# A change to a kernel

A Trainium2 kernel in raw Bass. Each change is traced through the code before it is run; then its result is given, and at the end why.

## The inputs

From the reference program:

~~~python
kernel_name = 'mk_xattn_ffn_d1_seqx_r8_d6ad13'
~~~

The reference program's inputs, by name, type and shape:

~~~text
x: float32 [2, 512, 128]
ctx_1024: float32 [2, 77, 128]
mask_BxSxS2_if1: int32 [2, 512, 77]
L0_xattn_Wq: float32 [128, 128]
L0_xattn_bq: float32 [128]
L0_xattn_Wk: float32 [128, 128]
L0_xattn_bk: float32 [128]
L0_xattn_Wv: float32 [128, 128]
L0_xattn_bv: float32 [128]
L0_xattn_Wo: float32 [128, 128]
L0_xattn_bo: float32 [128]
L0_ffn_Wg: float32 [128, 8]
L0_ffn_W1: float32 [8, 128, 512]
L0_ffn_b1: float32 [8, 512]
L0_ffn_W2: float32 [8, 512, 128]
L0_ffn_b2: float32 [8, 128]
~~~

## The kernel

This version passes the check below. Parts that the changes do not touch are left out, as marked.

~~~python
import concourse.bass as bass
from concourse import mybir
from contextlib import ExitStack
BATCH, SEQ, EMB = 2, 512, 128
KEYS = 77
HEADS = 16
HEAD_DIM = EMB // HEADS
EXPERTS = 8
HIDDEN = 512
TOP_K = 2
TOKENS = BATCH * SEQ
CAPACITY = 2 * TOP_K * TOKENS // EXPERTS
P = 128
TILES = TOKENS // P
BATCH_TILES = SEQ // P
HALF = 512
HALVES = TOKENS // HALF
HT = HALF // P
GH = 32 // HEAD_DIM
GROUPS = HEADS // GH
GCOLS = GH * KEYS
FLAT = HEADS * KEYS
CHUNKS = -(-FLAT // P)
QUADS = [(0, 4), (4, 8), (8, CHUNKS)]
PAIRS = [(c, g) for c in range(CHUNKS) for g in range(GROUPS)
         if g * GCOLS < min((c + 1) * P, FLAT) and (g + 1) * GCOLS > c * P]
NP = len(PAIRS)
HCH = HIDDEN // P
STEPS = HALVES * HCH
RING = 4
AHEAD = 3
PAIR = 2 * STEPS
LN_EPS = 1e-5
GATE_EPS = 1e-9
BIG = 3.0e38
TE = TILES * EXPERTS
PAR_A = [("wk", EMB), ("ctx", BATCH * KEYS), ("wv", EMB), ("bk", 1), ("bq", 1)]
PAR_B = [("wq", EMB), ("wo", EMB), ("wg", EXPERTS), ("b1", EXPERTS * HCH)]
# ... lines 39 to 45 left out
def xattn_moe(nc, x, par_a, par_b, bias_v, bias_o, w1, w2, b2, const, out):
    f32, f32r, bf16 = mybir.dt.float32, mybir.dt.float32r, mybir.dt.bfloat16
    ALU, ACT, AX = mybir.AluOpType, mybir.ActivationFunctionType, mybir.AxisListType
    SCALE = float(HEAD_DIM) ** -0.5
    col_a, width_a = columns(PAR_A)
    col_b, width_b = columns(PAR_B)
    col_c, width_c = columns(CONST)
    ctx = ExitStack()
    with ctx:
        def sb(name, shape, dt=f32):
            return ctx.enter_context(nc.sbuf_tensor(name, shape, dt))
        def sems(names):
            return [ctx.enter_context(nc.semaphore(n)) for n in names.split()]
        pa = sb("pa", [P, width_a])
        pb = sb("pb", [P, width_b])
        cst = sb("cst", [P, width_c])
        def A(name):
            return pa[:, col_a[name][0]:col_a[name][1]]
        def B(name):
            return pb[:, col_b[name][0]:col_b[name][1]]
        def C(name):
            return cst[:, col_c[name][0]:col_c[name][1]]
        X = sb("X", [P, TILES, EMB])
        bv_all = sb("bv_all", [P, NP * 32])
        bo_all = sb("bo_all", [P, EMB])
        b2_diag = sb("b2_diag", [TE, TILES, EMB])
        neg_half = sb("neg_half", [P, TILES])
        Xb = sb("Xb", [P, TILES, EMB])
        X1 = sb("X1", [P, TILES, EMB])
# ... lines 75 to 77 left out
        xn = sb("xn", [P, TILES, EMB])
        xnT = sb("xnT", [P, TOKENS])
        q_hi = sb("q_hi", [P, TOKENS], f32r)
        q_lo = sb("q_lo", [P, TOKENS], f32r)
        kt_hi = sb("kt_hi", [P, BATCH, KEYS], f32r)
        kt_lo = sb("kt_lo", [P, BATCH, KEYS], f32r)
        kb_hi = sb("kb_hi", [P, BATCH, GCOLS], f32r)
        kb_lo = sb("kb_lo", [P, BATCH, GCOLS], f32r)
        ctx_rep = sb("ctx_rep", [P, BATCH, CHUNKS * P])
        v_sum = sb("v_sum", [P, NP * 32])
# ... lines 88 to 93 left out
        attnT = sb("attnT", [P, 2, P])
        stats2 = sb("stats2", [P, 2, 6])
        mv2 = sb("mv2", [P, 2, 2])
        ln2 = sb("ln2", [P, 2, 3])
        xn2 = sb("xn2", [P, 2, EMB])
        x2_hi = sb("x2_hi", [P, TOKENS], f32r)
# ... lines 100 to 111 stand in the diff
        r_pm = sb("r_pm", [P, 2, TE])
        r_pos = sb("r_pos", [P, 2, TILES])
        r_wm = sb("r_wm", [P, 2, TE])
        gate = sb("gate", [P, TE])
        gateT = sb("gateT", [TE, P])
        gate_all = sb("gate_all", [P, EXPERTS, TOKENS])
# ... lines 118 to 123 left out
        b1_pair = sb("b1_pair", [P, 2 * HCH])
        h_hi = sb("h_hi", [P, RING, HALF], f32r)
        h_lo = sb("h_lo", [P, RING, HALF], f32r)
# ... lines 127 to 130 left out
        score = ctx.enter_context(nc.psum_tensor("score", [P, GROUPS, 512], f32))
        bank = {i: ctx.enter_context(nc.psum_tensor(f"bank{i}", [P, 512], f32)) for i in range(4, 8)}
        turned_bank = [bank[4], bank[5]]
# ... lines 134 to 147 stand in the diff
            "stats_done moments_done rstd_done normed norm_turned norm_copied")
        q_projected, q_hi_done, q_done, bo_added, upper_set, wg_done = sems(
            "q_projected q_hi_done q_done bo_added upper_set wg_done")
        scored, max_done, shift_done, turned, exp_done = sems(
            "scored max_done shift_done turned exp_done")
        weighted, rec_done, attn_done, projected, x1_done = sems(
# ... lines 154 to 161 stand in the diff
        w2_loaded = sems("w2_loaded0 w2_loaded1")
        slot_ready, w_hi_done, w1_split, w2_split = sems("slot_ready w_hi_done w1_split w2_split")
        b1_here, up_done, gelu_done, h_hi_done, h_done, down_done = sems(
            "b1_here up_done gelu_done h_hi_done h_done down_done")
        y_stashed, stash_gated, stash_added, y_gated_done, y_added = sems(
            "y_stashed stash_gated stash_added y_gated_done y_added")
        final_done, result_done, stored = sems("final_done result_done stored")
        gate_rows = nc.dram_tensor("gate_rows", (EXPERTS, TOKENS), f32, kind="Internal").ap()
        x_v = x.rearrange("(t p) e -> p t e", p=P)
# ... lines 171 to 187 stand in the diff
                sp.dma_start(w2_raw[:, u, :].rearrange("p (c d) -> p c d", c=HCH),
                             w2_v[:, bass.ds(e, 1), :, :].rearrange("p a c d -> p (a c) d"))\
                    .then_inc(w2_loaded[u], 16)
            for e in range(2):
                load_expert(e, e)
            for e in range(2, 4):
# ... lines 194 to 205 stand in the diff
                    sp.wait_ge(w2_split, i * 2 + (u - 1))
                    load_expert(i * 2 + u, u)
            for s in range(HALVES):
                sp.wait_ge(result_done, s + 1)
                sp.dma_start(out_v[:, s * HT:(s + 1) * HT, :],
                             result[:, s * HT:(s + 1) * HT, :]).then_inc(stored, 16)
            sp.wait_ge(stored, 16 * HALVES)
        @block.gpsimd
        def _(pool):
            chain = [0]
            def link(ins):
                chain[0] += 1
                ins.then_inc(pool_chain, 1)
                pool.wait_ge(pool_chain, chain[0])
            nc.gpsimd.memset(neg_half[:], -0.5).then_inc(consts_set, 1)
            nc.gpsimd.memset(ctx_rep[:, :, FLAT:CHUNKS * P], 0.0).then_inc(zeros_set, 1)
# ... lines 222 to 240 stand in the diff
            pool.wait_ge(ld_bo, 16)
            pool.wait_ge(ld_x0, 16)
            pool.wait_ge(ld_x1, 16)
# ... lines 244 to 248 left out
            pool.wait_ge(ld_pb, 16)
# ... lines 250 to 252 left out
            def split(n, u, raw, hi, lo, loaded, level, signal):
# ... lines 254 to 257 left out
                pool.wait_ge(w_hi_done, n)
                nc.gpsimd.tensor_tensor(lo[:, u, :], raw[:, u, :], hi[:, u, :].bitcast(f32),
                                        ALU.subtract).then_inc(signal, 1)
# ... lines 261 to 270 stand in the diff
                nc.gpsimd.tensor_scalar(xn2[:, p, :], X1[:, t, :], ln2[:, p, 1:2], ln2[:, p, 2:3],
                                        ALU.add, ALU.mult).then_inc(xn2_done, 1)
            split(1, 0, w1_raw, w1_hi, w1_lo, w1_loaded, 16, w1_split)
# ... lines 274 to 298 left out
            last = 2 * EXPERTS - 2 * HALVES
            for m in range(2 * HALVES):
# ... lines 301 to 308 left out
                if m < HALVES:
                    pool.wait_ge(y_added, last - 3 * HALVES + m + 1)
                else:
                    pool.wait_ge(stash_added, m - HALVES + 1)
                half = y_sum[:, s * HALF:(s + 1) * HALF]
                nc.gpsimd.tensor_tensor(half, half, y_stash[:, m, :], ALU.add).then_inc(stash_added, 1)
            pool.wait_ge(stash_added, 2 * HALVES)
            for m in range(last, last + HALVES):
# ... lines 317 to 323 stand in the diff
            act.dma_start(b2_diag[:], b2).then_inc(ld_b2, 16)
            def copy_ctx(b):
                c = A("ctx")[:, b * KEYS:(b + 1) * KEYS]
# ... lines 327 to 352 stand in the diff
                    act.wait_ge(turned, u + 1)
                    if t >= 2 and j == 0:
                        act.wait_ge(weighted, t - 1)
                    nc.scalar.activation(probs[:, t % 2, c0 * P:c1 * P],
                                         turned_bank[u % 2][:, 0:(c1 - c0) * P], ACT.Exp,
# ... lines 358 to 372 stand in the diff
                nc.scalar.activation(score[:, r, :], score[:, r, :], ACT.Gelu,
                                     bias=b1_pair[:, u * HCH + c:u * HCH + c + 1]).then_inc(gelu_done, 1)
                act.wait_ge(gelu_done, n + 1)
# ... lines 376 to 392 stand in the diff
                    hidden(i * PAIR + j, j, False)
        @block.vector
        def _(dve):
            chain = [0]
            def link(ins):
                chain[0] += 1
                ins.then_inc(dve_chain, 1)
                dve.wait_ge(dve_chain, chain[0])
            def bc(ap, shape):
                return ap.broadcast_to(shape)
            def moments(s):
                dve.wait_ge(ld_x0 if s == 0 else ld_x1, 16)
                for t in range(s * HT, (s + 1) * HT):
                    nc.vector.bn_stats(stats[:, t, :], X[:, t, :]).then_inc(stats_done, 1)
# ... lines 407 to 409 left out
            def normalise(s):
                dve.wait_ge(rstd_done, s + 1)
# ... lines 412 to 430 stand in the diff
            nc.vector.tensor_scalar(kt_hi[:], kt, A("bk"), None, ALU.add).then_inc(kt_hi_done, 1)
# ... lines 432 to 445 stand in the diff
            def maximum(t, a):
                dve.wait_ge(scored, 2 * t + a + 1)
                nc.vector.tensor_reduce(
                    mx[:, t % 2, 2 * a * GH:2 * (a + 1) * GH].rearrange("p (g h) -> p g h", g=2),
                    pair_view(score[:, 2 * a:2 * a + 2, 0:GCOLS]), AX.X, ALU.max).then_inc(max_done, 1)
# ... lines 451 to 460 left out
            def reciprocal(t):
                dve.wait_ge(weighted, t + 1)
                nc.vector.reciprocal(rec[:, t % 2, :], out_bank[:, P:2 * P]).then_inc(rec_done, 1)
            def divide(t):
                dve.wait_ge(rec_done, t + 1)
                if t >= 2:
                    dve.wait_ge(projected, t - 1)
                nc.vector.tensor_tensor(attnT[:, t % 2, :], out_bank[:, 0:P], rec[:, t % 2, :], ALU.mult)\
                    .then_inc(attn_done, 1)
            def residual(t):
# ... lines 471 to 477 stand in the diff
                nc.vector.bn_stats(stats2[:, t % 2, :], X1[:, t, :]).then_inc(stats2_done, 1)
            def moments_of(t):
                dve.wait_ge(stats2_done, t + 1)
                if t >= 2:
                    dve.wait_ge(xn2_done, t - 1)
# ... lines 483 to 499 stand in the diff
                    residual(k - 3)
                if k < TILES:
                    shift(k, 1)
                if 0 <= k - 3 < TILES:
                    stats_of(k - 3)
                if 0 <= k - 4 < TILES:
                    low_x2(k - 4)
                if 0 <= k - 3 < TILES:
# ... lines 508 to 516 stand in the diff
                return ap.rearrange("p c (t e) -> p c t e", e=EXPERTS)
            def per_tile(ap):
                return bc(ap.unsqueeze(2), [P, TILES, EXPERTS])
            rank = bc(C("rank").unsqueeze(1), [P, TILES, EXPERTS])
            top, best, top2, best2, total, den = (r_top[:, j, :] for j in range(6))
            flat = "p c n -> p (c n)"
            def shift_logits():
                dve.wait_ge(logits_done, TILES)
                link(nc.vector.tensor_reduce(top, te(logits), AX.X, ALU.max))
                nc.vector.tensor_tensor(te(r_l[:]), te(logits), per_tile(top), ALU.subtract)\
                    .then_inc(logits_shifted, 1)
            def first_choice():
# ... lines 529 to 532 left out
            def second_choice():
                link(nc.vector.scalar_tensor_tensor(out=r_b[:], in0=r_m[:, 0, :], scalar=-BIG,
                                                    in1=logits, op0=ALU.mult, op1=ALU.add))
                link(nc.vector.tensor_reduce(top2, te(r_b[:]), AX.X, ALU.max))
                link(nc.vector.tensor_tensor(te(r_a[:]), te(r_b[:]), per_tile(top2), ALU.is_equal))
                link(nc.vector.tensor_tensor(te(r_a[:]), te(r_a[:]), rank, ALU.mult))
# ... lines 539 to 551 stand in the diff
                link(nc.vector.tensor_tensor(den, r_g[:, 0, :], r_g[:, 1, :], ALU.add))
                link(nc.vector.tensor_scalar(den, den, GATE_EPS, None, ALU.add))
                link(nc.vector.reciprocal(den, den))
                link(nc.vector.tensor_tensor(r_g[:], r_g[:], bc(den.unsqueeze(1), [P, 2, TILES]), ALU.mult))
            def drop_beyond_capacity():
                dve.wait_ge(placed, 1)
                link(nc.vector.tensor_tensor(r_pm[:].rearrange(flat), place, r_m[:].rearrange(flat), ALU.mult))
                link(nc.vector.tensor_reduce(r_pos[:], cte(r_pm[:]), AX.X, ALU.add))
                link(nc.vector.tensor_scalar(r_pos[:], r_pos[:], float(CAPACITY), None, ALU.is_lt))
                link(nc.vector.tensor_tensor(r_g[:], r_g[:], r_pos[:], ALU.mult))
# ... lines 562 to 571 stand in the diff
            def gated(m, e, s, first):
                dve.wait_ge(down_done, m * HCH + HCH)
                if not first:
                    dve.wait_ge(y_added, m - (2 * HALVES + 1))
                nc.vector.tensor_tensor(
# ... lines 577 to 587 stand in the diff
                    stash(j // HCH - 1)
            def pair(i, first):
                for j in range(PAIR):
                    low(i * PAIR + j, j % RING)
                    m = j // HCH - 1
                    if j == 1 and first:
                        stash(2 * HALVES - 1)
                        for e in range(2, EXPERTS):
                            dve.wait_ge(gate_spread[e], 16)
# ... lines 597 to 609 left out
        def _(pe):
            mm, turn = nc.tensor.matmul, nc.tensor.transpose
            ident = C("ident")
            def three(o, w_hi, w_lo, m_hi, m_lo, start, stop):
# ... lines 614 to 630 stand in the diff
                    o = v_bank(b)[:, n * 32:(n + len(groups)) * 32]
                    n += len(groups)
# ... lines 633 to 638 stand in the diff
            pe.wait_ge(ld_cst, 16)
            turn_norm(0)
# ... lines 641 to 650 stand in the diff
                    if t >= 1:
                        pe.wait_ge(shift_done, 2 * (t - 1) + a + 1)
                    for n, (w, m) in enumerate(((q_lo, kb_hi), (q_hi, kb_lo), (q_hi, kb_hi))):
                        for g in (2 * a, 2 * a + 1):
                            rows = slice(32 * g, 32 * (g + 1))
# ... lines 656 to 663 stand in the diff
                        pe.wait_ge(exp_done, u - 1)
                    for c in range(c0, c1):
                        last = turn(turned_bank[u % 2][:, (c - c0) * P:(c - c0 + 1) * P],
                                    shifted[:, t % 2, c * P:(c + 1) * P], ident)
                    last.then_inc(turned, 1)
            by_group = [[n for n, (_, g_) in enumerate(PAIRS) if g_ == g] for g in range(GROUPS)]
            order = [(g, r) for r in range(max(map(len, by_group))) for g in range(GROUPS)
                     if r < len(by_group[g])]
            def weigh(t):
                b = t // BATCH_TILES
                if t >= 1:
                    pe.wait_ge(attn_done, t)
                pe.wait_ge(exp_done, 3 * (t + 1))
                for what, col in ((v_ones, P), (v_blk[:, b], 0)):
                    for g, r in order:
                        n = by_group[g][r]
                        c = PAIRS[n][0]
                        last = mm(out_bank[32 * g:32 * (g + 1), col:col + P], what[:, n, :],
                                  probs[:, t % 2, c * P:(c + 1) * P],
                                  start=(r == 0), stop=(r == len(by_group[g]) - 1))
# ... lines 684 to 697 stand in the diff
                three(logits[:, t * EXPERTS:(t + 1) * EXPERTS], x2_hi[:, tt], x2_lo[:, tt],
                      wg_hi[:], wg_lo[:], True, True).then_inc(logits_done, 1)
            def up(n, u, s, c, r, first):
                if not first:
                    pe.wait_ge(h_done, n - (RING - 1))
# ... lines 703 to 710 left out
            def step_up(i, j, first):
                if j % STEPS == 0:
                    pe.wait_ge(w1_split, i * 2 + (j // STEPS + 1))
                up(i * PAIR + j, j // STEPS % 2, j // HCH % HALVES, j % HCH, j % RING, first)
            def step_down(i, j, stashed, first):
                m = j // HCH
                if j % STEPS == 0:
                    pe.wait_ge(w2_split, i * 2 + (j // STEPS + 1))
                if j % HCH == 0:
                    if stashed > 0:
                        pe.wait_ge(y_stashed, stashed)
# ... lines 722 to 744 stand in the diff
                        pe.wait_ge(v_ones_set, 1)
                    weigh(k - 2)
                if 0 <= k - 4 < TILES:
                    if k == 4:
# ... lines 749 to 761 stand in the diff
                pe.wait_ge(consts_set, 2)
                place4 = place.rearrange("p (c t e) -> p c t e", c=2, e=EXPERTS)
                masks = r_m[:].rearrange("p c (t e) -> p c t e", e=EXPERTS)
# ... lines 765 to 768 left out
                for t in range(TILES):
                    last = mm(place4[:, 1], ones_bf[:],
                              masks[:, 0, t:t + 1, :].broadcast_to([P, TILES, EXPERTS]),
                              start=False, stop=(t == TILES - 1))
                last.then_inc(placed, 1)
# ... lines 774 to 781 stand in the diff
                if j == TURN_AT:
                    turn_gates()
# ... lines 784 to 794 left out
            def final_add(s, src, stop):
                for t in range(HT):
                    last = mm(final_bank[s][:, t * P:(t + 1) * P], src[:, t * P:(t + 1) * P], ident,
# ... lines 798 to 814 left out
def constants():
    import numpy as np
    ident = np.eye(P)
    head = np.arange(P)[:, None] // HEAD_DIM % GH == np.arange(GH)[None, :]
# ... lines 819 to 821 left out
    upper = np.arange(P)[:, None] < np.arange(P)[None, :]
    rank = np.broadcast_to(EXPERTS - np.arange(EXPERTS), (P, EXPERTS))
    return np.concatenate([ident, head, vmask, upper, rank], axis=1).astype(np.float32)
def kernel(x, ctx_1024, mask_BxSxS2_if1, L0_xattn_Wq, L0_xattn_bq, L0_xattn_Wk, L0_xattn_bk,
# ... lines 826 to 832 left out
    par_a = np.concatenate([a(L0_xattn_Wk).T, ctx_t, a(L0_xattn_Wv).T, a(L0_xattn_bk)[:, None],
# ... lines 834 to 853 left out
~~~

## The check

Each version is built for the chip and then run in the instruction-level simulator with its race detector on. The run must end, and the outputs must be finite and agree with the reference within bounds. A version can fail by a data race, a semaphore race, a deadlock, NaN or inf, wrong values, a read of memory that it has not written, or a refusal by the build. The simulator fills memory that was never written with NaN and refuses most reads of bytes that still belong to an earlier tile.

## Change 1, to the kernel above

~~~diff
--- before.py
+++ after.py
@@ -100,12 +100,15 @@
         x2_lo = sb("x2_lo", [P, TOKENS], f32r)
         wg_hi = sb("wg_hi", [P, EXPERTS], f32r)
         wg_lo = sb("wg_lo", [P, EXPERTS], f32r)
+        warm = sb("warm", [P, 512], bf16)
+        table = sb("table", [P, 1])
         ones_bf = sb("ones_bf", [P, P], bf16)
         upper_bf = sb("upper_bf", [P, P], bf16)
         r_l = sb("r_l", [P, TE])
         r_e = sb("r_e", [P, TE])
         r_a = sb("r_a", [P, TE])
         r_b = sb("r_b", [P, TE])
+        r_c = sb("r_c", [P, TE])
         r_m = sb("r_m", [P, 2, TE], bf16)
         r_top = sb("r_top", [P, 6, TILES])
         r_g = sb("r_g", [P, 2, TILES])
@@ -134,14 +137,17 @@
         out_bank, mixed_bank = bank[6], bank[7]
         y_bank = [bank[4], bank[5]]
         final_bank = [bank[6], bank[7]]
+        turned_x2 = mixed_bank[:, 0:P]
         logits = mixed_bank[:, P:P + TE]
+        projection = mixed_bank[:, 2 * P:3 * P]
         place = out_bank[:, 0:2 * TE]
         gate_turn = out_bank[0:TE, 2 * P:3 * P]
         ld_pa, ld_pb, ld_cst, ld_x0, ld_x1, ld_bv, ld_bo, ld_b2 = sems(
             "ld_pa ld_pb ld_cst ld_x0 ld_x1 ld_bv ld_bo ld_b2")
-        pool_chain, dve_chain, consts_set, zeros_set, v_ones_set = sems(
-            "pool_chain dve_chain consts_set zeros_set v_ones_set")
-        keys_projected, kt_hi_done, kt_done, kb_done = sems("keys_projected kt_hi_done kt_done kb_done")
+        pool_chain, dve_chain, consts_set, zeros_set, v_ones_set, warm_set, table_loaded = sems(
+            "pool_chain dve_chain consts_set zeros_set v_ones_set warm_set table_loaded")
+        keys_projected, kt_hi_done, kt_done, kb_hi_done, kb_lo_done = sems(
+            "keys_projected kt_hi_done kt_done kb_hi_done kb_lo_done")
         ctx_copied, values_projected, v_sum_done, values_set = sems(
             "ctx_copied values_projected v_sum_done values_set")
         stats_done, moments_done, rstd_done, normed, norm_turned, norm_copied = sems(
@@ -154,8 +160,8 @@
             "weighted rec_done attn_done projected x1_done")
         stats2_done, moments2_done, xn2_done, xn2_turned, x2_hi_done, x2_done = sems(
             "stats2_done moments2_done xn2_done xn2_turned x2_hi_done x2_done")
-        logits_done, logits_shifted, gates_exp, masks_done, placed, gate_done = sems(
-            "logits_done logits_shifted gates_exp masks_done placed gate_done")
+        logits_done, logits_shifted, tanh_done, root_done, squared, masks_done, placed, gate_done = sems(
+            "logits_done logits_shifted tanh_done root_done squared masks_done placed gate_done")
         gate_turned, gateT_done, gate_stored = sems("gate_turned gateT_done gate_stored")
         gate_spread = sems(" ".join(f"gate_spread{i}" for i in range(EXPERTS)))
         w1_loaded = sems("w1_loaded0 w1_loaded1")
@@ -171,17 +177,26 @@
         out_v = out.rearrange("(t p) e -> p t e", p=P)
         w1_v = w1.rearrange("e d f -> d e f")
         w2_v = w2.rearrange("e (c p) d -> p e c d", p=P)
-        PLACE_AT, TURN_AT = 7, 11
-        def q_bank(s):
-            return score[:, 0, :] if s == 0 else mixed_bank[:]
+        SHIFT_AT, FIRST_AT, SECOND_AT, ROOT_AT, GATES_AT, WEIGHTS_AT, DROP_AT = 1, 2, 3, 4, 6, 7, 8
+        TANH_AT, SQUARE_AT, GATE_COPY_AT, GATE_STORE_AT = 3, 6, 12, 15
+        PLACE_AT, TURN_AT = 4, 9
+        WARM_UP = 9
+        DRAIN_UP = {TILES: (0, 1), TILES + 1: (2, 3)}
+        DRAIN_HIDDEN = {TILES + 1: (0,), TILES + 2: (1, 2)}
+        DRAIN_LOW = {TILES + 2: (0,), TILES + 3: (1,)}
+        DRAIN_DOWN = {TILES + 2: (0,), TILES + 3: (1,)}
+        Q_PIECES = [(0, P), (P, HALF), (HALF, TOKENS)]
+        def q_piece(n):
+            a, b = Q_PIECES[n]
+            return (mixed_bank if n == 2 else out_bank)[:, a % HALF:a % HALF + b - a]
         def v_bank(b):
             return (out_bank if b == 0 else mixed_bank)[:, 0:NP * 32]
         block = ctx.enter_context(nc.Block())
         @block.sync
         def _(sp):
             sp.dma_start(X[:, 0:HT, :], x_v[:, 0:HT, :]).then_inc(ld_x0, 16)
-            sp.dma_start(pa[:], par_a).then_inc(ld_pa, 16)
             sp.dma_start(cst[:], const).then_inc(ld_cst, 16)
+            sp.dma_start(X[:, HT:TILES, :], x_v[:, HT:TILES, :]).then_inc(ld_x1, 16)
             def load_expert(e, u):
                 sp.dma_start(w1_raw[:, u, :], w1_v[:, bass.ds(e, 1), :].rearrange("p a f -> p (a f)"))\
                     .then_inc(w1_loaded[u], 16)
@@ -194,12 +209,6 @@
                 sp.wait_ge(w1_split, e - 1)
                 sp.wait_ge(w2_split, e - 1)
                 load_expert(e, e % 2)
-            sp.wait_ge(gateT_done, 1)
-            sp.dma_start(gate_rows.rearrange("e (t p) -> t e p", p=P), gateT[:]).then_inc(gate_stored, 16)
-            sp.wait_ge(gate_stored, 16)
-            for e in [*range(2, EXPERTS), 0, 1]:
-                sp.dma_start(gate_all[:, e, :], gate_rows[e, :].partition_broadcast(P))\
-                    .then_inc(gate_spread[e], 16)
             with sp.Fori(2, EXPERTS // 2) as i:
                 for u in range(2):
                     sp.wait_ge(w1_split, i * 2 + (u - 1))
@@ -222,19 +231,23 @@
             nc.gpsimd.memset(shifted[:, :, FLAT:CHUNKS * P], 0.0).then_inc(zeros_set, 1)
             nc.gpsimd.memset(ones_bf[:], 1.0).then_inc(consts_set, 1)
             pool.wait_ge(consts_set, 1)
-            for s in range(HALVES):
+            def root(s):
                 pool.wait_ge(moments_done, HT * (s + 1))
                 sl = slice(s * HT, (s + 1) * HT)
                 link(nc.gpsimd.tensor_scalar(rstd[:, sl], mv[:, sl, 1], LN_EPS, None, ALU.add))
                 nc.gpsimd.tensor_tensor(rstd[:, sl], rstd[:, sl], neg_half[:, sl], ALU.pow)\
                     .then_inc(rstd_done, 1)
-                if s == 0:
-                    pool.wait_ge(ld_cst, 16)
-                    pool.wait_ge(kt_done, 1)
-                    for j in range(GH):
-                        nc.gpsimd.tensor_scalar(kb_lo[:, :, j * KEYS:(j + 1) * KEYS], kt_lo[:].bitcast(f32),
-                                                C("head")[:, j:j + 1], 1.0, ALU.mult, ALU.mult)\
-                            .then_inc(kb_done, 1)
+            def low_keys(b):
+                for j in range(GH):
+                    nc.gpsimd.tensor_scalar(kb_lo[:, b, j * KEYS:(j + 1) * KEYS], kt_lo[:, b, :].bitcast(f32),
+                                            C("head")[:, j:j + 1], 1.0, ALU.mult, ALU.mult)\
+                        .then_inc(kb_lo_done, 1)
+            root(0)
+            pool.wait_ge(ld_cst, 16)
+            pool.wait_ge(kt_done, 1)
+            low_keys(0)
+            root(1)
+            low_keys(1)
             vm = C("vmask").rearrange("p (n j) -> p n j", n=NP)
             nc.gpsimd.tensor_copy(v_ones[:].rearrange("p n (j d) -> p n j d", j=GH),
                                   vm.unsqueeze(3).broadcast_to([P, NP, GH, HEAD_DIM])).then_inc(v_ones_set, 1)
@@ -261,10 +274,12 @@
             def norm2(t):
                 p = t % 2
                 pool.wait_ge(moments2_done, t + 1)
+                nc.gpsimd.tensor_scalar(ln2[:, p, 0:1], mv2[:, p, 1:2], LN_EPS, None, ALU.add)\
+                    .then_inc(pool_chain, 1)
                 nc.gpsimd.tensor_scalar(ln2[:, p, 1:2], mv2[:, p, 0:1], -1.0, None, ALU.mult)\
                     .then_inc(pool_chain, 1)
-                chain[0] += 1
-                link(nc.gpsimd.tensor_scalar(ln2[:, p, 0:1], mv2[:, p, 1:2], LN_EPS, None, ALU.add))
+                pool.wait_ge(pool_chain, chain[0] + 1)
+                chain[0] += 2
                 link(nc.gpsimd.tensor_tensor(ln2[:, p, 2:3], ln2[:, p, 0:1], neg_half[:, 0:1], ALU.pow))
                 if t >= 2:
                     pool.wait_ge(xn2_turned, t - 1)
@@ -317,7 +332,7 @@
                 add_up(m, m % HALVES)
         @block.scalar
         def _(act):
-            act.dma_start(X[:, HT:TILES, :], x_v[:, HT:TILES, :]).then_inc(ld_x1, 16)
+            act.dma_start(pa[:], par_a).then_inc(ld_pa, 16)
             act.dma_start(pb[:], par_b).then_inc(ld_pb, 16)
             act.dma_start(bv_all[:], bias_v.partition_broadcast(P)).then_inc(ld_bv, 16)
             act.dma_start(bo_all[:], bias_o.partition_broadcast(P)).then_inc(ld_bo, 16)
@@ -327,26 +342,36 @@
                 nc.scalar.activation(ctx_rep[:, b, 0:FLAT].rearrange("p (h k) -> p h k", h=HEADS),
                                      c.unsqueeze(1).broadcast_to([P, HEADS, KEYS]), ACT.Copy)\
                     .then_inc(ctx_copied, 1)
-            def copy_norm(s):
-                act.wait_ge(norm_turned, s + 1)
-                nc.scalar.activation(xnT[:, s * HALF:(s + 1) * HALF], bank[4 + s][:], ACT.Copy)\
+            def copy_norm(n):
+                a, b = Q_PIECES[n]
+                act.wait_ge(norm_turned, n + 1)
+                nc.scalar.activation(xnT[:, a:b], bank[4 + a // HALF][:, a % HALF:a % HALF + b - a], ACT.Copy)\
                     .then_inc(norm_copied, 1)
-            def high_q(s):
-                act.wait_ge(q_projected, s + 1)
-                nc.scalar.activation(q_hi[:, s * HALF:(s + 1) * HALF], q_bank(s), ACT.Identity,
-                                     bias=A("bq")).then_inc(q_hi_done, 1)
+            def high_q(n):
+                a, b = Q_PIECES[n]
+                act.wait_ge(q_projected, n + 1)
+                nc.scalar.activation(q_hi[:, a:b], q_piece(n), ACT.Identity, bias=A("bq")).then_inc(q_hi_done, 1)
+            def high_keys(b):
+                for j in range(GH):
+                    nc.scalar.activation(kb_hi[:, b, j * KEYS:(j + 1) * KEYS], kt_hi[:, b, :].bitcast(f32),
+                                         ACT.Copy, scale=C("head")[:, j:j + 1]).then_inc(kb_hi_done, 1)
+            def biases(i):
+                nc.scalar.activation(b1_pair[:], pb[:, bass.ds(i * (2 * HCH) + col_b["b1"][0], 2 * HCH)],
+                                     ACT.Copy).then_inc(b1_here, 1)
+                act.wait_ge(b1_here, i + 1)
+            act.wait_ge(consts_set, 1)
+            nc.scalar.activation(table[:], neg_half[:, 0:1], ACT.Exp).then_inc(table_loaded, 1)
             act.wait_ge(ld_pa, 16)
-            copy_ctx(0)
             act.wait_ge(ld_cst, 16)
             act.wait_ge(kt_hi_done, 1)
-            for j in range(GH):
-                nc.scalar.activation(kb_hi[:, :, j * KEYS:(j + 1) * KEYS], kt_hi[:].bitcast(f32), ACT.Copy,
-                                     scale=C("head")[:, j:j + 1]).then_inc(kb_done, 1)
+            high_keys(0)
             copy_norm(0)
-            copy_ctx(1)
             high_q(0)
             copy_norm(1)
             high_q(1)
+            high_keys(1)
+            copy_ctx(0)
+            copy_norm(2)
             def exps(t):
                 for j, (c0, c1) in enumerate(QUADS):
                     u = 3 * t + j
@@ -358,15 +383,8 @@
                                          scale=SCALE).then_inc(exp_done, 1)
             def high_x2(t):
                 act.wait_ge(xn2_turned, t + 1)
-                nc.scalar.activation(x2_hi[:, t * P:(t + 1) * P], mixed_bank[:, 0:P], ACT.Copy)\
+                nc.scalar.activation(x2_hi[:, t * P:(t + 1) * P], turned_x2, ACT.Copy)\
                     .then_inc(x2_hi_done, 1)
-            for k in range(TILES + 4):
-                if 0 <= k - 1 < TILES:
-                    exps(k - 1)
-                if 0 <= k - 4 < TILES:
-                    high_x2(k - 4)
-            act.wait_ge(logits_shifted, 1)
-            nc.scalar.activation(r_e[:], r_l[:], ACT.Exp).then_inc(gates_exp, 1)
             def hidden(n, j, first):
                 u, c, r = j // STEPS, j % HCH, j % RING
                 act.wait_ge(up_done, n + 1)
@@ -376,17 +394,39 @@
                 if not first:
                     act.wait_ge(down_done, n - (RING - 1))
                 nc.scalar.activation(h_hi[:, r, :], score[:, r, :], ACT.Copy).then_inc(h_hi_done, 1)
-            def biases(i):
-                nc.scalar.activation(b1_pair[:], pb[:, bass.ds(i * (2 * HCH) + col_b["b1"][0], 2 * HCH)],
-                                     ACT.Copy).then_inc(b1_here, 1)
-                act.wait_ge(b1_here, i + 1)
-            act.wait_ge(ld_pb, 16)
-            biases(0)
-            for j in range(PAIR):
+            for k in range(TILES + 4):
+                if 0 <= k - 1 < TILES:
+                    exps(k - 1)
+                if k == 1:
+                    high_q(2)
+                    copy_ctx(1)
+                    act.wait_ge(ld_pb, 16)
+                    biases(0)
+                if 0 <= k - 4 < TILES:
+                    high_x2(k - 4)
+                for j in DRAIN_HIDDEN.get(k, ()):
+                    hidden(j, j, True)
+            for j in range(sum(map(len, DRAIN_HIDDEN.values())), PAIR):
                 hidden(j, j, j < RING)
-                if j == TURN_AT:
+                if j == TANH_AT:
+                    act.wait_ge(logits_shifted, 1)
+                    nc.scalar.activation(r_e[:], r_l[:], ACT.Tanh, scale=1.0 / 8).then_inc(tanh_done, 1)
+                if j == SQUARE_AT:
+                    act.wait_ge(root_done, 1)
+                    nc.scalar.activation(r_c[:], r_c[:], ACT.Square).then_inc(squared, 1)
+                    act.wait_ge(squared, 1)
+                    nc.scalar.activation(r_c[:], r_c[:], ACT.Square).then_inc(squared, 1)
+                if j == GATE_COPY_AT:
                     act.wait_ge(gate_turned, 1)
                     nc.scalar.activation(gateT[:], gate_turn, ACT.Copy).then_inc(gateT_done, 1)
+                    act.wait_ge(gateT_done, 1)
+                    act.dma_start(gate_rows.rearrange("e (t p) -> t e p", p=P), gateT[:])\
+                        .then_inc(gate_stored, 16)
+                if j == GATE_STORE_AT:
+                    act.wait_ge(gate_stored, 16)
+                    for e in [*range(2, EXPERTS), 0, 1]:
+                        act.dma_start(gate_all[:, e, :], gate_rows[e, :].partition_broadcast(P))\
+                            .then_inc(gate_spread[e], 16)
             with act.Fori(1, EXPERTS // 2) as i:
                 biases(i)
                 for j in range(PAIR):
@@ -412,19 +452,23 @@
                 for t in range(s * HT, (s + 1) * HT):
                     nc.vector.tensor_scalar(xn[:, t, :], X[:, t, :], mv[:, t, 0:1], rstd[:, t:t + 1],
                                             ALU.subtract, ALU.mult).then_inc(normed, 1)
-            def low_q(s):
-                dve.wait_ge(q_hi_done, s + 1)
-                nc.vector.scalar_tensor_tensor(
-                    out=q_lo[:, s * HALF:(s + 1) * HALF], in0=q_bank(s), scalar=A("bq"),
-                    in1=q_hi[:, s * HALF:(s + 1) * HALF].bitcast(f32),
-                    op0=ALU.add, op1=ALU.subtract).then_inc(q_done, 1)
+            def low_q(n):
+                a, b = Q_PIECES[n]
+                dve.wait_ge(q_hi_done, n + 1)
+                nc.vector.scalar_tensor_tensor(out=q_lo[:, a:b], in0=q_piece(n), scalar=A("bq"),
+                                               in1=q_hi[:, a:b].bitcast(f32), op0=ALU.add, op1=ALU.subtract)\
+                    .then_inc(q_done, 1)
             def values(b):
                 dve.wait_ge(values_projected, b + 1)
+                if b == 0:
+                    dve.wait_ge(ld_bv, 16)
+                    dve.wait_ge(v_ones_set, 1)
                 nc.vector.tensor_tensor(v_sum[:], v_bank(b), bv_all[:], ALU.add).then_inc(v_sum_done, 1)
                 dve.wait_ge(v_sum_done, b + 1)
                 nc.vector.tensor_tensor(v_blk[:, b].rearrange("p n w -> p (n w)"), v_sum[:],
                                         v_ones[:].rearrange("p n w -> p (n w)"), ALU.mult)\
                     .then_inc(values_set, 1)
+            nc.vector.memset(warm[:], 1.0).then_inc(warm_set, 1)
             moments(0)
             dve.wait_ge(keys_projected, 1)
             kt = mixed_bank[:, 0:BATCH * KEYS].rearrange("p (b k) -> p b k", b=BATCH)
@@ -432,14 +476,9 @@
             dve.wait_ge(kt_hi_done, 1)
             nc.vector.scalar_tensor_tensor(out=kt_lo[:], in0=kt, scalar=A("bk"), in1=kt_hi[:].bitcast(f32),
                                            op0=ALU.add, op1=ALU.subtract).then_inc(kt_done, 1)
+            normalise(0)
+            low_q(0)
             moments(1)
-            normalise(0)
-            normalise(1)
-            low_q(0)
-            dve.wait_ge(ld_cst, 16)
-            nc.vector.tensor_copy(upper_bf[:], C("upper")).then_inc(upper_set, 1)
-            dve.wait_ge(ld_bv, 16)
-            dve.wait_ge(v_ones_set, 1)
             dve.wait_ge(zeros_set, 2)
             def pair_view(ap3):
                 return ap3.rearrange("p g (h k) -> p g h k", k=KEYS)
@@ -471,7 +510,7 @@
                 dve.wait_ge(projected, t + 1)
                 if t % HT == 0:
                     dve.wait_ge(bo_added, t // HT + 1)
-                nc.vector.tensor_tensor(X1[:, t, :], mixed_bank[:, 0:P], Xb[:, t, :], ALU.add)\
+                nc.vector.tensor_tensor(X1[:, t, :], projection, Xb[:, t, :], ALU.add)\
                     .then_inc(x1_done, 1)
             def stats_of(t):
                 dve.wait_ge(x1_done, t + 1)
@@ -483,17 +522,19 @@
                 nc.vector.bn_aggr(mv2[:, t % 2, :], stats2[:, t % 2, :]).then_inc(moments2_done, 1)
             def low_x2(t):
                 dve.wait_ge(x2_hi_done, t + 1)
-                nc.vector.tensor_tensor(x2_lo[:, t * P:(t + 1) * P], mixed_bank[:, 0:P],
+                nc.vector.tensor_tensor(x2_lo[:, t * P:(t + 1) * P], turned_x2,
                                         x2_hi[:, t * P:(t + 1) * P].bitcast(f32), ALU.subtract)\
                     .then_inc(x2_done, 1)
+            def low(n, r):
+                dve.wait_ge(h_hi_done, n + 1)
+                nc.vector.tensor_tensor(h_lo[:, r, :], score[:, r, :], h_hi[:, r, :].bitcast(f32),
+                                        ALU.subtract).then_inc(h_done, 1)
             for k in range(TILES + 4):
                 if 0 <= k - 3 < TILES:
                     reciprocal(k - 3)
+                    divide(k - 3)
                 if k < TILES:
                     maximum(k, 0)
-                if 0 <= k - 3 < TILES:
-                    divide(k - 3)
-                if k < TILES:
                     shift(k, 0)
                     maximum(k, 1)
                 if 0 <= k - 3 < TILES:
@@ -508,9 +549,16 @@
                     moments_of(k - 3)
                 if k == 0:
                     low_q(1)
+                    normalise(1)
+                    dve.wait_ge(ld_cst, 16)
+                    nc.vector.tensor_copy(upper_bf[:], C("upper")).then_inc(upper_set, 1)
+                if k == 1:
                     values(0)
-                if k == 1:
+                    low_q(2)
+                if k == 2:
                     values(1)
+                for j in DRAIN_LOW.get(k, ()):
+                    low(j, j)
             def te(ap):
                 return ap.rearrange("p (t e) -> p t e", e=EXPERTS)
             def cte(ap):
@@ -539,13 +587,19 @@
                 link(nc.vector.tensor_reduce(best2, te(r_a[:]), AX.X, ALU.max))
                 nc.vector.tensor_tensor(te(r_m[:, 1, :]), te(r_a[:]), per_tile(best2), ALU.is_equal)\
                     .then_inc(masks_done, 1)
+            def root_of_exp():
+                dve.wait_ge(tanh_done, 1)
+                link(nc.vector.tensor_scalar(r_c[:], r_e[:], -1.0, 1.0, ALU.mult, ALU.add))
+                link(nc.vector.reciprocal(r_c[:], r_c[:]))
+                nc.vector.scalar_tensor_tensor(out=r_c[:], in0=r_e[:], scalar=1.0, in1=r_c[:],
+                                               op0=ALU.add, op1=ALU.mult).then_inc(root_done, 1)
             def gates_of_choices():
-                dve.wait_ge(gates_exp, 1)
+                dve.wait_ge(squared, 2)
                 dve.wait_ge(masks_done, 1)
-                link(nc.vector.tensor_reduce(total, te(r_e[:]), AX.X, ALU.add))
+                link(nc.vector.tensor_reduce(total, te(r_c[:]), AX.X, ALU.add))
                 link(nc.vector.reciprocal(total, total))
                 link(nc.vector.tensor_tensor(cte(r_pm[:]), cte(r_m[:]),
-                                             bc(te(r_e[:]).unsqueeze(1), [P, 2, TILES, EXPERTS]), ALU.mult))
+                                             bc(te(r_c[:]).unsqueeze(1), [P, 2, TILES, EXPERTS]), ALU.mult))
                 link(nc.vector.tensor_reduce(r_g[:], cte(r_pm[:]), AX.X, ALU.add))
                 link(nc.vector.tensor_tensor(r_g[:], r_g[:], bc(total.unsqueeze(1), [P, 2, TILES]), ALU.mult))
             def weights_of_choices():
@@ -562,10 +616,6 @@
                 link(nc.vector.tensor_tensor(cte(r_wm[:]), cte(r_m[:]),
                                              bc(r_g[:].unsqueeze(3), [P, 2, TILES, EXPERTS]), ALU.mult))
                 nc.vector.tensor_tensor(gate[:], r_wm[:, 0, :], r_wm[:, 1, :], ALU.add).then_inc(gate_done, 1)
-            def low(n, r):
-                dve.wait_ge(h_hi_done, n + 1)
-                nc.vector.tensor_tensor(h_lo[:, r, :], score[:, r, :], h_hi[:, r, :].bitcast(f32),
-                                        ALU.subtract).then_inc(h_done, 1)
             def stash(m):
                 dve.wait_ge(down_done, HCH * (m + 1))
                 nc.vector.tensor_copy(y_stash[:, m, :], y_bank[m % HALVES][:]).then_inc(y_stashed, 1)
@@ -577,11 +627,12 @@
                     y_gated[:, s, :], y_bank[s][:],
                     gate_all[:].rearrange("p e t -> p (e t)")[:, bass.ds(e * TOKENS + s * HALF, HALF)],
                     ALU.mult).then_inc(y_gated_done, 1)
-            between = {0: first_choice, 1: second_choice, 3: gates_of_choices, 4: weights_of_choices,
-                       8: drop_beyond_capacity}
-            shift_logits()
+            between = {SHIFT_AT: shift_logits, FIRST_AT: first_choice, SECOND_AT: second_choice,
+                       ROOT_AT: root_of_exp, GATES_AT: gates_of_choices, WEIGHTS_AT: weights_of_choices,
+                       DROP_AT: drop_beyond_capacity}
             for j in range(PAIR):
-                low(j, j % RING)
+                if j >= sum(map(len, DRAIN_LOW.values())):
+                    low(j, j % RING)
                 if j in between:
                     between[j]()
                 if j % HCH == 1 and j > HCH:
@@ -614,17 +665,21 @@
                 mm(o, w_lo, m_hi, start=start, stop=False)
                 mm(o, w_hi, m_lo, start=False, stop=False)
                 return mm(o, w_hi, m_hi, start=False, stop=stop)
-            def turn_norm(s):
-                for t in range(s * HT, (s + 1) * HT):
+            def turn_norm(n):
+                a, b = Q_PIECES[n]
+                for t in range(a // P, b // P):
                     pe.wait_ge(normed, t + 1)
-                    last = turn(bank[4 + s][:, (t % HT) * P:(t % HT + 1) * P], xn[:, t, :], ident)
+                    last = turn(bank[4 + a // HALF][:, (t % HT) * P:(t % HT + 1) * P], xn[:, t, :], ident)
                 last.then_inc(norm_turned, 1)
-            def project_q(s):
-                pe.wait_ge(norm_copied, s + 1)
-                mm(q_bank(s), B("wq"), xnT[:, s * HALF:(s + 1) * HALF], start=True, stop=True)\
-                    .then_inc(q_projected, 1)
+            def project_q(n):
+                a, b = Q_PIECES[n]
+                pe.wait_ge(norm_copied, n + 1)
+                mm(q_piece(n), B("wq"), xnT[:, a:b], start=True, stop=True).then_inc(q_projected, 1)
             def project_v(b):
                 pe.wait_ge(ctx_copied, b + 1)
+                pe.wait_ge(q_done, b + 2)
+                if b == 0:
+                    pe.wait_ge(zeros_set, 1)
                 n = 0
                 for c in range(CHUNKS):
                     groups = [g for c_, g in PAIRS if c_ == c]
@@ -633,6 +688,9 @@
                     last = mm(o, ctx_rep[:, b, c * P:(c + 1) * P],
                               A("wv")[:, groups[0] * 32:(groups[-1] + 1) * 32], start=True, stop=True)
                 last.then_inc(values_projected, 1)
+            pe.wait_ge(warm_set, 1)
+            for _ in range(WARM_UP):
+                mm(score[:, 0, :], warm[:, 0:P], warm[:], start=True, stop=True)
             pe.wait_ge(ld_pa, 16)
             mm(mixed_bank[:, 0:BATCH * KEYS], A("wk"), A("ctx"), start=True, stop=True)\
                 .then_inc(keys_projected, 1)
@@ -641,10 +699,6 @@
             pe.wait_ge(ld_pb, 16)
             project_q(0)
             turn_norm(1)
-            pe.wait_ge(kt_done, 1)
-            project_q(1)
-            pe.wait_ge(zeros_set, 1)
-            project_v(0)
             def scores(t):
                 b, tt = t // BATCH_TILES, slice(t * P, (t + 1) * P)
                 for a in range(2):
@@ -656,8 +710,9 @@
                             last = mm(score[:, g, 0:GCOLS], w[rows, tt], m[rows, b, :],
                                       start=(n == 0), stop=(n == 2))
                     last.then_inc(scored, 1)
-            def turns(t):
-                for j, (c0, c1) in enumerate(QUADS):
+            def turns(t, quads):
+                for j in quads:
+                    c0, c1 = QUADS[j]
                     u = 3 * t + j
                     pe.wait_ge(shift_done, 2 * t + (1 if c1 * P <= 2 * GCOLS else 2))
                     if u >= 2:
@@ -684,14 +739,14 @@
                 last.then_inc(weighted, 1)
             def project(t):
                 pe.wait_ge(attn_done, t + 1)
-                if t >= 2:
-                    pe.wait_ge(x2_done, t - 1)
-                mm(mixed_bank[:, 0:P], attnT[:, t % 2, :], B("wo"), start=True, stop=True)\
-                    .then_inc(projected, 1)
+                if t >= 1:
+                    pe.wait_ge(x1_done, t)
+                mm(projection, attnT[:, t % 2, :], B("wo"), start=True, stop=True).then_inc(projected, 1)
             def turn_x2(t):
                 pe.wait_ge(xn2_done, t + 1)
-                pe.wait_ge(x1_done, min(t + 2, TILES))
-                turn(mixed_bank[:, 0:P], xn2[:, t % 2, :], ident).then_inc(xn2_turned, 1)
+                if t >= 1:
+                    pe.wait_ge(x2_done, t)
+                turn(turned_x2, xn2[:, t % 2, :], ident).then_inc(xn2_turned, 1)
             def project_logits(t):
                 pe.wait_ge(x2_done, t + 1)
                 tt = slice(t * P, (t + 1) * P)
@@ -722,23 +777,31 @@
                     elif not first:
                         pe.wait_ge(y_gated_done, i * 4 + (m - 1 - 2 * HALVES))
                 down(i * PAIR + j, i * 4 + m, j // STEPS, m % HALVES, j % HCH, j % RING, first)
-            pe.wait_ge(kb_done, 2 * GH)
-            pe.wait_ge(q_done, 1)
             for k in range(TILES + 4):
                 if k < TILES:
-                    if k == BATCH_TILES:
-                        pe.wait_ge(q_done, 2)
+                    b = k // BATCH_TILES
+                    if k % BATCH_TILES == 0:
+                        pe.wait_ge(kb_hi_done, GH * (b + 1))
+                        pe.wait_ge(kb_lo_done, GH * (b + 1))
+                    pe.wait_ge(q_done, 1 if k == 0 else 2 + b)
                     scores(k)
+                if k == 0:
+                    project_q(1)
+                    turn_norm(2)
+                    pe.wait_ge(kt_done, 1)
+                    project_v(0)
+                if 0 <= k - 1 < TILES:
+                    if k == 1:
+                        pe.wait_ge(norm_copied, 3)
+                    turns(k - 1, (0, 1))
+                if 0 <= k - 4 < TILES:
+                    turn_x2(k - 4)
                 if 0 <= k - 3 < TILES:
                     if k == 3:
                         pe.wait_ge(values_set, 2)
                     project(k - 3)
                 if 0 <= k - 1 < TILES:
-                    if k == 1:
-                        pe.wait_ge(norm_copied, 2)
-                    turns(k - 1)
-                if 0 <= k - 4 < TILES:
-                    turn_x2(k - 4)
+                    turns(k - 1, (2,))
                 if 0 <= k - 2 < TILES:
                     if k == 2:
                         pe.wait_ge(values_set, 1)
@@ -749,13 +812,16 @@
                         pe.wait_ge(wg_done, 1)
                     project_logits(k - 4)
                 if k == 1:
-                    pe.wait_ge(q_done, 2)
+                    project_q(2)
                     project_v(1)
                 if k == TILES:
                     pe.wait_ge(shift_done, 2 * TILES)
-                    step_up(0, 0, True)
-                if k in (TILES + 1, TILES + 2):
-                    step_up(0, k - TILES, True)
+                for j in DRAIN_UP.get(k, ()):
+                    step_up(0, j, True)
+                for j in DRAIN_DOWN.get(k, ()):
+                    if j == 0:
+                        pe.wait_ge(exp_done, 3 * TILES)
+                    step_down(0, j, 0, True)
             def place_choices():
                 pe.wait_ge(masks_done, 1)
                 pe.wait_ge(upper_set, 1)
@@ -774,8 +840,11 @@
             def turn_gates():
                 pe.wait_ge(gate_done, 1)
                 turn(gate_turn, gate[:], ident).then_inc(gate_turned, 1)
-            for j in range(PAIR):
-                step_up(0, j + AHEAD, j + AHEAD < RING)
+            ups = sum(map(len, DRAIN_UP.values()))
+            for j in range(sum(map(len, DRAIN_DOWN.values())), PAIR):
+                for n in range(ups, j + AHEAD + 1):
+                    step_up(0, n, n < RING)
+                ups = max(ups, j + AHEAD + 1)
                 step_down(0, j, max(j // HCH - 1, 0), True)
                 if j == PLACE_AT:
                     place_choices()
~~~

### Trace

1. The diff, in order.
   - New SBUF `warm`, `table`, `r_c`.
   - `mixed_bank` (bank 7) is split by columns: `turned_x2` 0:128, `logits` 128:192, `projection` 256:384.
   - `kb_done` is split into `kb_hi_done`/`kb_lo_done`. `gates_exp` becomes `tanh_done`, `root_done`, `squared`.
   - q comes in three pieces: out_bank 0:128, out_bank 128:512, mixed_bank 0:512.
   - Sync and Activation swap the `pa` and second X loads; the gate store and spread move to Activation.
   - Pool gets `root`/`low_keys`, and `norm2` gets a different chain.
   - Activation and Vector are reordered, with hidden/low steps in the drain.
   - PE gets warm-up matmuls, split `turns`, `turn_x2` before `project`, new waits in both, and drain up/down steps.

2. Loads and new buffers. `ld_pa`, `ld_x1` and `ld_cst` keep one DMA each. `warm` is memset by Vector before `pe.wait_ge(warm_set, 1)`. `table` reads `neg_half` after `consts_set` 1, which is Pool's first memset. Warm-up writes score bank 0, which later PE matmuls restart with `start=True`. Nothing is read unwritten here.

3. Is the q prologue a deadlock?
   - Vector: moments(0), kt_hi, kt_lo, normalise(0) (needs rstd_done 1), low_q(0).
   - Pool: root(0) needs moments_done 4, then kt_done, low_keys(0), root(1).
   - PE: turn_norm(0) needs normed 1, project_q(0) needs norm_copied 1, turn_norm(1) needs normed 4.
   - Activation: high_keys(0), copy_norm(0), high_q(0), copy_norm(1), high_q(1).
   - scores(0) needs kb_hi 4, kb_lo 4 and q_done 1. project_q(1) then releases high_q(1), and low_q(1) follows Vector's shift(0,1). Every source precedes its waiter.

4. Banks in the prologue. turn_norm(1) writes bank 4 after project_q(0) waited norm_copied 1, so copy_norm(0) has finished. project_q(1) writes out_bank after scores(0) waited q_done 1, so both readers of piece 0 are done. project_v(0) waits `q_done, b + 2` = 2. project_q(2) writes bank 7 after kt_done; project_v(1) waits q_done 3. project(0) at k=3 waits values_set 2. These are whole-bank orders.

5. k=1 across engines. PE: scores(1) at q_done 2, norm_copied 3, turns(0) quads 0, 1, then 2 (exp_done 1), project_q(2), project_v(1). Activation: exps(0), high_q(2), copy_ctx(1). Vector: maximum/shift(1), values(0) with its moved `ld_bv` and `v_ones_set` waits, low_q(2). project_v(1) receives ctx_copied 2 and q_done 3. No cycle.

6. Scores of the second batch: at k=4, kb counts reach 8 and q_done 3; high_keys(1) and low_keys(1) were issued long before.

7. `norm2` increments `pool_chain` twice and waits only for the first. Can the other increment satisfy that wait? Both are issued on Pool in order; with FIFO the add is counted first. The pow's `link` then waits for all three, covering `ln2[:, p, 1:2]` before xn2 reads it.

8. Bank 7 in the steady loop, at k=4. PE now issues turn_x2(0) (xn2_done 1), then `project(1)`:
   `pe.wait_ge(attn_done, t + 1)`, `pe.wait_ge(x1_done, t)`, then `mm(projection, ...)`.
   Waits are attn_done 2 and x1_done 1. Activation, once xn2_turned is 1, runs high_x2(0), reading `turned_x2` in the same bank and all four quadrants. Does anything order that read with project(1)?
   - attn_done 2 comes from divide(1), at the head of Vector's k=4, before low_x2(0), and does not depend on x2_hi_done.
   - x1_done 1 comes from residual(0) at k=3.
   - turns(3, (0,1)) before them waits only on exps of earlier tiles and shift.
   So no wait leads from x2_hi_done 1 to project(1).

9. The removed order. The old `project(t)` waited `x2_done, t - 1`, and the old `turn_x2` waited `x1_done, min(t + 2, TILES)`. Together these made transpose, its two readers, projection and residual take bank 7 in turn. The new waits cover only the bytes: x1_done t frees columns 256:384, x2_done t frees 0:128.

10. Is disjoint columns enough? The Trainium skill's PSUM page states that a TensorE write and a ScalarE or VectorE access to the same bank and quadrant collide even at disjoint columns, and must be guarded by bank × quadrant. project(1) is issued immediately behind turn_x2(0), whose completion also releases high_x2(0), so overlap is likely. A second pair also exists: residual(1) on Vector reads `projection` once projected is 2, unordered with high_x2(0) on Activation. Middle trip k=6: project(3) needs attn_done 4, x1_done 3, while high_x2(2) reads; the same gap. At k=10, project(7) against high_x2(6). At k=11 no project remains.

11. project_logits(0) also writes bank 7, columns 128:136. It waits x2_done 1, and low_x2(0) follows residual(1) in Vector's queue, so that write is ordered behind the readers.

12. Drain. step_up 0, 1 at k=8 follow shift_done 16; 2, 3 at k=9. hidden(0) is in Activation k=9, low(0) in Vector k=10, step_down(0) at k=10 after exp_done 24, so banks 4 and 5 are free. `up` for steps 0–3 uses token half 0, and x2_done 5 was waited by k=8. Main loop: ups=4, j=2 issues steps 4 and 5 (h_done 1, 2). Vector resumes low at 2, Activation hidden at 3. Pool's split order partly lies in omitted lines.

13. Gates. r_e = tanh(x/8); (1+r)/(1−r) = e^{x/4}, squared twice gives e^x. Shifted logits are ≤ 0, so 1−r ≥ 1. Chain: logits_shifted (j=1), tanh (j=3), root (4), two squares (6) with `squared` 1 between, gates wait 2. place at PE j=4 needs masks from Vector j=3; turn at 9 needs Vector j=8; copy at 12, store and spread at 12 and 15 with gate_stored 16. All consistent.

14. Weighing. Values, semaphores and deadlock close on the printed lines. The open fault is bank 7: a PE write to `projection` with nothing ordering it against high_x2's read of the same bank, on every trip k=4 to 10. The forecast is a PSUM bank conflict, reported as a data race. The doubt is whether the detector judges by bank or by bytes, since by bytes the accesses are disjoint and the version would pass.

Verdict before the run: it fails with a data race (chance of passing: 42 in 100).

### Result

The version failed with a data race.

~~~text
PsumBankConflict: PSUM bank conflict (core 0): Activation READ(bank7) and the earlier DVE READ(bank7) both use PSUM bank 7, partitions 0-31, and nothing orders them: the earlier instruction is DVE instruction #62 and engine Activation is only synchronized with DVE instructions through #58.
Prior Instruction I-794 : DVE TensorTensor wait:S[projected]>=2 out=[dt.float32@X1_set+128:[[1024, 128], [1, 128]]] in=[dt.float32@bank7_set+256:[[512, 128], [1, 128]], dt.float32@Xb_set+128:[[1024, 128], [1, 128]]] op=AluOpType.add  update:S[x1_done]++1
Current Instruction I-398 : ACT Activation wait:S[xn2_turned]>=1 out=[dt.float32r@x2_hi_set:[[1024, 128], [1, 128]]] in=[dt.float32@bank7_set:[[512, 128], [1, 128]], 0, 1, 0] func=ActivationFunctionType.Copy  update:S[x2_hi_done]++1
~~~

## Trying a fix

Step 10 found it as its second pair. I-794 is residual(1), waiting for projected 2 and reading bank7+256. I-398 is high_x2(0), waiting for xn2_turned 1. Both read bank 7; Activation knows DVE only through #58, and the residual is #62.

~~~diff
--- before.py
+++ after.py
@@ -742,7 +742,10 @@
                 if t >= 1:
                     pe.wait_ge(x1_done, t)
+                if t >= 2:
+                    pe.wait_ge(x2_done, t - 1)
                 mm(projection, attnT[:, t % 2, :], B("wo"), start=True, stop=True).then_inc(projected, 1)
             def turn_x2(t):
                 pe.wait_ge(xn2_done, t + 1)
+                pe.wait_ge(x1_done, min(t + 2, TILES))
                 if t >= 1:
                     pe.wait_ge(x2_done, t)
@@ -795,6 +798,4 @@
                         pe.wait_ge(norm_copied, 3)
                     turns(k - 1, (0, 1))
-                if 0 <= k - 4 < TILES:
-                    turn_x2(k - 4)
                 if 0 <= k - 3 < TILES:
                     if k == 3:
@@ -803,4 +804,6 @@
                 if 0 <= k - 1 < TILES:
                     turns(k - 1, (2,))
+                if 0 <= k - 4 < TILES:
+                    turn_x2(k - 4)
                 if 0 <= k - 2 < TILES:
                     if k == 2:
~~~

In each trip project(k-3) now follows low_x2(k-5), and turn_x2(k-4) follows residual(k-3), so the readers of bank 7 take turns. Moving the transpose behind project and the last turns avoids a deadlock: Vector runs residual before low_x2, and Activation finishes exps before high_x2. The column split, split turns and drain steps stay. The remaining risk is a second fault in the reordered prologue, the drain or left-out lines; those waits recount cleanly. Chance of passing: 85 in 100.

The patched version passed the check.

The run confirms that bank 7's accesses are now ordered in the simulator; the patched version was not run on a chip. The patch cures the fault but gives up `turn_x2` before `project`. Its `x2_done` wait adds no order: `attn_done` already follows `low_x2(k-5)` in Vector's queue. Against the deadlock, only the place behind `project` is needed, since `residual(k-3)` waits for it: on the printed lines, nothing that `turn_x2(k-4)` waits for comes from `turns(k-1, (2,))` (the body of `shift` is left out). A wait for `x1_done, min(t + 2, TILES)` in `high_x2` would likely do too, keeping that order. No hunk was tested alone.

## Why change 1 failed

The rule is in the message and in the Trainium skill's PSUM page: two engines on one bank and quadrant collide, reads against reads and disjoint columns included. Before the change, `turn_x2` waited `x1_done, min(t + 2, TILES)`, which ordered this pair. By that page an overlap on a chip raises an error and mostly returns wrong data, so the results on a chip could be wrong (not run).

The trace in hindsight. The forecast was right. Step 10 decided it: its second pair is exactly the one reported.

The pair put first is wrong for most trips. Step 8 looks for an order in one direction only, and step 10 builds on it: "overlap is likely", and at k=6 "the same gap". In fact `exps(k-1)` precedes `high_x2(k-4)` and waits for the last quad's `turned` (12 at k=4, 18 at k=6), which PE issues after `project`. The projection write is therefore done first. Step 14, "on every trip k=4 to 10", should be k=9 and 10 only, where no exps remain. The patched version orders both pairs.

The result settles step 14's doubt: the detector judges by bank. Step 12 partly rested on left-out lines.

To carry over. When a change narrows PSUM waits to column ranges of one bank, list every engine that reads or writes that bank, reader pairs included. For each pair on two different engines that share a quadrant, look for an order in either direction, through waits elsewhere in each queue too; one direction is enough.
